# A change to a kernel

A Trainium2 kernel in Tile for eight cores. Each change is traced through the code before it is run; then its result is given, and at the end why.

## The inputs

From the reference program:

~~~python
kernel_name = 'mk_xattn_ffn_d1_seqx_r2_9a7529'
~~~

The reference program's inputs, by name, type and shape, before any split over the cores:

~~~text
x: bfloat16 [4, 1024, 512]
ctx_1024: bfloat16 [4, 1024, 512]
L0_ffn_weight: bfloat16 [512, 512]
~~~

## The kernel

This version passes the check below.

~~~python
import ml_dtypes
import numpy as np
import concourse.bass as bass
from concourse import mybir
from concourse.libnrt import logical_to_physical_core_id, get_dma_mask_from_physical, PhysicalAddress
BF = mybir.dt.bfloat16
F32 = mybir.dt.float32
ALU = mybir.AluOpType
ACTF = mybir.ActivationFunctionType
ET = mybir.EngineType
P = 128
D = 512
NJ = 4
OW = 64
LN_EPS = 1e-5
QOFF = 192.0
def input_shard_spec():
    return {
        "x": (("core_a", "core_b"), None, None),
        "ctx_1024": (("core_a", "core_b"), None, None),
        "L0_ffn_weight": (("core_a", "core_b", "hbm"), None),
    }
def _tables():
    h = np.array([[1.0]])
    while h.shape[0] < P:
        h = np.block([[h, h], [h, -h]])
    z = h.copy()
    z[:, 0] = 0.0
    return np.concatenate([z, h, z, -h, h, h, h, -h], 1).astype(ml_dtypes.bfloat16)
class _Chip:
    def __init__(self, arm):
        self.rank = arm.logical % 8
        self.base = arm.logical - self.rank
        self.arm = arm
    def to(self, rank):
        tgt = PhysicalAddress.from_phys(
            logical_to_physical_core_id(self.base + rank, self.arm.node_id_4), node_id=self.arm.node_id_4)
        return tgt, get_dma_mask_from_physical(self.arm.pa.phys, tgt.phys)
    def engines_from(self, rank):
        src = logical_to_physical_core_id(self.base + rank, self.arm.node_id_4)
        return bin(get_dma_mask_from_physical(src, self.arm.pa.phys)).count("1")
ARRIVE = [[(0, 2), (1,), (3,)], [(0,), (2,), (1,), (3,)], [(0,), (2,), (1,), (3,)], [(0,), (2,), (1,), (3,)]]
HALVED = (1, 2)
OWN = (0, 1, 2)
SHARERS = (1, 2, 2, 1)
DVE_KE = ()
DVE_Q = {(0, 0), (0, 1), (1, 0), (2, 0), (3, 0)}
DVE_XE = ()
ROTATE = (0, 1, 2)
ROTATE2 = (1, 2)
ORDER = """
KT0a KE0a LS0a LS0b LQ0 LR0 XQ0 KT0b KE0b LS1a Q0a Q0b KT1a KE1a LQ1 WABS SC0_0 XK1 LR1 XQ1 SM0_0 SC1_0 KT3a WT
SE1_0 Q1a XN1 KT2a KE2a XK2 AT0_0 X10 BF0 WY KE3a WC WS LS2a LQ2 AT1_0 SC1_2 SM1_2 SC2_0 LR2 WTR XK3 WE XT0 XE0
SE2_0 Q2a AT1_2 SC2_4 WX X11 LS3a SQ0 XN2 SD0 SM2_4 HD0 SQ1 SD1 MX0 LQ3 XQ2 QM0 AT2_0 QZ0 AT2_4 SC3_0 SE3_0 BF1 X12
SC3_6 LR3 BG1 XT1 QT0 Q3a SC3_4 RF0 XE1 HD1 BF2 BG2 QE0 FF0 RF1 OS0 SE3_4 XT2 AT3_0 SQ2 SD2 XN3 MX1 QM1 RF2 OUT0
SM3_6 SHIP0 QZ1 QT1 XE2 HD2 QE1 AT3_4 AT3_6 MX2 QM2 QZ2 FF1 XQ3 X13a XT3a XE3a X13b XT3b OS1 OUT1a SHIP1a XE3b OUT1b
QT2 QE2 SHIP1b HD3a HD3b MX3a SQ3 MX3b SD3 RF3 MF3 FF2 QM3 QZ3a QT3a OS2 OUT2a OUT2b QZ3b SHIP2a SHIP2b QE3a QT3b
FF3q FF3p QE3b FF3a OS3 OUT3a SHIP3a FF3b OUT3b SHIP3b
"""
def kernel(tc, ins, outs):
    nc = tc.nc
    x, ctx, w, out = ins["x"], ins["ctx_1024"], ins["L0_ffn_weight"], outs[0]
    h_dram = nc.inline_tensor(_tables(), name="hadamard_table")
    def par(eng):
        return eng.snap(eng.partition_id() % 2)
    with (
        tc.tile_pool(name="const", bufs=1) as const,
        tc.tile_pool(name="psT", bufs=2, space=bass.MemoryType.PSUM) as psT,
        tc.tile_pool(name="psS", bufs=2, space=bass.MemoryType.PSUM) as psS,
        tc.tile_pool(name="psA", bufs=2, space=bass.MemoryType.PSUM) as psA,
        tc.tile_pool(name="psH", bufs=1, space=bass.MemoryType.PSUM) as psH,
        tc.tile_pool(name="psO", bufs=1, space=bass.MemoryType.PSUM) as psO,
    ):
        def buf(name, *shape, dt=BF, p=P):
            return const.tile([p, *shape], dt, name=name)
        J = range(NJ)
        recv = buf("recv", NJ, 8, D)
        eye2 = buf("eye2", 2, 2, P)
        eye = eye2[:, 0, 0, :]
        tri = buf("tri", 2, P)
        mask = buf("mask", 2, P)
        hm = buf("hm", 2, 2, 2, P)
        zero = buf("zero", D)
        w_nat = buf("w_nat", D, p=OW)
        w_mine = buf("w_mine", 4, OW)
        wT = buf("wT", 8, 4, OW)
        KT = buf("KT", 2 * NJ, 4, P)
        Q = buf("Q", 2 * NJ, D)
        xs = [buf(f"xs{j}", 1 if j else 2, D) for j in J]
        ks = [buf(f"ks{j}", 1 if j else 2, D) for j in J]
        xq = [buf(f"xq{j}", D) for j in J]
        scT = [buf(f"scT{j}", 2 * j + 2, P) for j in J]
        x1 = [buf(f"x1{j}", D) for j in J]
        x1T = [buf(f"x1T{j}", 2, 2, P) for j in J]
        y = [buf(f"y{j}", D) for j in J]
        qT = [buf(f"qT{j}", 4, P) for j in J]
        junk = [buf(f"junk{j}", D) for j in J]
        epsc = buf("epsc", 3, dt=F32)
        warm = buf("warm", 1, dt=F32)
        def sm(nm, *shape):
            return [buf(f"{nm}{j}", *shape, dt=F32) for j in J]
        st, mv, rs, rr = sm("st", 2, 6), sm("mv", 2, 2), sm("rs", 2), sm("rr", 3, 2)
        nm, ss, fl, rf, mx, am, qm, osc = (sm(n, 1) for n in ("nm", "ss", "fl", "rf", "mx", "am", "qm", "osc"))
        with tc.collective(replica_groups=[list(range(8))], shared_outs=[recv[:], wT[:], KT[:], Q[:]], sems=6 + sum(len(g) for g in ARRIVE) + len(HALVED)) as cc, \
                tc.manual_schedule(engines={ET.PE, ET.Activation, ET.DVE, ET.Pool, ET.SP}):
            w_sem, sent, p_sems = cc.sems[0], cc.sems[1], cc.sems[2:6]
            out_sems, n = [], 6
            for j in J:
                out_sems.append({b: cc.sems[n + i] for i, g in enumerate(ARRIVE[j]) for b in g})
                n += len(ARRIVE[j])
            upper_sems = dict(zip(HALVED, cc.sems[n:]))
            def rows(t, j):
                return t[0, 256 * j:256 * j + 256, :].rearrange("(i q) d -> i q d", q=2)
            nc.vector.memset(zero[:], 0.0)
            def WU(n):
                pz = psS.tile([P, D], F32, name="ps")
                for _ in range(n):
                    nc.tensor.matmul(pz[:], zero[:, 0:P], zero[:], start=True, stop=True)
            WU(4)
            p_pe = par(nc.tensor)
            WU(1)
            nc.vector.memset(epsc[:, 0:1], LN_EPS)
            nc.vector.memset(epsc[:, 1:2], LN_EPS * D * 1e-10)
            nc.vector.memset(warm[:], 1.0)
            nc.scalar.activation(warm[:], warm[:], ACTF.Sqrt)
            for q in range(2):
                for t, src in ((xs, x), (ks, ctx)):
                    nc.sync.dma_start(out=t[0][:, q, :], in_=rows(src, 0)[:, q, :])
            p_act, p_sp = par(nc.scalar), par(nc.sync)
            for eng, p, load in ((nc.scalar, p_act, ((ks, ctx, 1), (xs, x, 1))),
                                 (nc.sync, p_sp, ((ks, ctx, 2), (xs, x, 2), (ks, ctx, 3), (xs, x, 3)))):
                for t, src, j in load:
                    eng.dma_start(out=t[j][:], in_=rows(src, j)[:, bass.ds(p, 1), :])
                    if eng is nc.scalar and t is xs:
                        eng.dma_start(out=w_nat[:], in_=w[:, :])
            nc.sync.dma_start(out=hm[:], in_=h_dram[:, :].rearrange("p (a b c f) -> p a b c f", a=2, b=2, c=2))
            nc.gpsimd.memset(eye2[:], 1.0)
            nc.gpsimd.memset(eye2[:, 1, 1, :], -1.0)
            nc.gpsimd.affine_select(eye2[:], eye2[:], [[0, 4], [1, P]], ALU.is_equal, 0.0, base=0, channel_multiplier=-1)
            nc.gpsimd.memset(tri[:], 1.0)
            nc.gpsimd.affine_select(tri[:], tri[:], [[1, 2], [1, P]], ALU.is_gt, 0.0, base=0, channel_multiplier=-1)
            p_pool = par(nc.gpsimd)
            own_pool = bass.ds(p_pool, 1)
            nc.gpsimd.tensor_copy(mask[:, 0, :], tri[:, 1, :])
            nc.gpsimd.tensor_copy(mask[:, 1:2, :], tri[:, own_pool, :])
            live, got = {}, {}
            u1 = {j: buf(f"u{j}", D) for j in ROTATE}
            u2 = {j: buf(f"v{j}", D) for j in ROTATE2}
            mx2 = buf("mx2", 2, dt=F32)
            ws = buf("ws", 4, dt=F32, p=OW)
            wabs, wa, wb, wq = (buf(n, D, p=OW) for n in ("wabs", "wa", "wb", "wq"))
            def WABS():
                nc.scalar.activation(wabs[:], w_nat[:], ACTF.Abs, accum_out=ws[:, 0:1])
            def WT():
                v = nc.vector
                v.tensor_scalar(ws[:, 0:1], ws[:, 0:1], 1.0 / D, 1e-5, ALU.mult, ALU.max)
                v.reciprocal(ws[:, 1:2], ws[:, 0:1])
                v.tensor_scalar(ws[:, 2:3], ws[:, 0:1], 1.0 / 7.0, None, ALU.mult)
                v.tensor_scalar(ws[:, 3:4], ws[:, 0:1], -QOFF / 7.0, None, ALU.mult)
            def WY():
                nc.scalar.activation(wa[:], w_nat[:], ACTF.Copy, bias=QOFF, scale=ws[:, 1:2])
            def WC():
                nc.vector.tensor_scalar(wb[:], wa[:], QOFF + 1.0, QOFF - 1.0, ALU.min, ALU.max)
            def WS():
                nc.scalar.activation(wq[:], wb[:], ACTF.Identity, bias=ws[:, 3:4], scale=ws[:, 2:3])
            def WTR():
                live["w"] = pw = psT.tile([P, 4, OW], BF, name="pT")
                for c in range(4):
                    nc.tensor.transpose(pw[:, c, :], wq[:, c * P:(c + 1) * P], eye[0:OW, 0:OW])
            def WE():
                nc.scalar.copy(w_mine[:], live["w"][:])
            def WX():
                for arm in tc.SwitchCoreId([ET.Pool], n=256):
                    chip = _Chip(arm)
                    free, sends = 0xFFFF, []
                    for r in sorted(range(8), key=lambda r: bin(chip.to(r)[1]).count("1")):
                        tgt, m = chip.to(r)
                        mine = [e for e in range(16) if (m & free) >> e & 1][:2]
                        assert len(mine) == 2
                        em = sum(1 << e for e in mine)
                        free &= ~em
                        sends.append(bass.RemoteDMATransfer(
                            dma_engine_mask=em, srcs=[w_mine[:]],
                            dsts=[bass.Dst(wT[:, chip.rank, :, :], rid=tgt.rid, pnc=tgt.pnc, write_sem=w_sem.sem)]))
                    cc.remote_dma_fused(sends, local_sem=sent)
                cc.wait_inc(w_sem, 16, acquire=[wT[:]])
            def KTt(j, q):
                live["kt", j, q] = pk = psT.tile([P, 4, P], BF, name="pT")
                for c in range(4):
                    nc.tensor.transpose(pk[:, c, :], ks[j][:, q, c * P:(c + 1) * P], eye)
            def KE(j, q):
                pk = live["kt", j, q]
                if (j, q) in DVE_KE:
                    nc.vector.tensor_copy(KT[:, 2 * j + q, :, :], pk[:])
                else:
                    nc.scalar.copy(KT[:, 2 * j + q, :, :], pk[:])
            def mine(j):
                return 1 if j else 2
            def sibling(t, j, sem, also=()):
                for arm in tc.SwitchCoreId([ET.Pool], n=256):
                    chip = _Chip(arm)
                    tgt, m = chip.to(chip.rank ^ 1)
                    assert bin(m).count("1") == chip.engines_from(chip.rank ^ 1) == 16
                    cc.remote_dma(t[:, 2 * j + 1], t[:, 2 * j], remote_sem=p_sems[sem], local_sem=sent,
                                  pid=tgt.pnc, routing_id=tgt.rid, dma_engine_mask=m)
                got.setdefault(sem, []).append(t[:, 2 * j + 1])
                if len(got[sem]) == SHARERS[sem]:
                    cc.wait_inc(p_sems[sem], 16 * len(got[sem]), acquire=got[sem])
            def XK(j):
                sibling(KT, j, j - 1)
            def XN(j):
                sibling(Q, j, j)
            def LS(j, q):
                nc.vector.bn_stats(st[j][:, q, :], xs[j][:, q, :])
                nc.vector.bn_aggr(mv[j][:, q, :], st[j][:, q, :])
            def LQ(j):
                nc.scalar.activation(rs[j][:, 0:mine(j)], mv[j][:, 0:mine(j), 1], ACTF.Sqrt, bias=epsc[:, 0:1])
            def LR(j):
                v = slice(0, mine(j))
                nc.vector.reciprocal(rr[j][:, 0, v], rs[j][:, v])
                nc.vector.scalar_tensor_tensor(rr[j][:, 1, v], mv[j][:, v, 0], -1.0, rr[j][:, 0, v], ALU.mult, ALU.mult)
            def QA(j, q):
                e = nc.vector if (j, q) in DVE_Q else nc.gpsimd
                e.tensor_scalar(Q[:, 2 * j + q, :], xs[j][:, q, :], rr[j][:, 0, q:q + 1], rr[j][:, 1, q:q + 1],
                                ALU.mult, ALU.add)
            def XQ(j):
                v, own = slice(0, mine(j)), slice(0, 1) if j else own_pool
                nc.gpsimd.tensor_scalar(rr[j][:, 2, v], rr[j][:, 0, v], 1.0, None, ALU.add)
                nc.gpsimd.tensor_scalar(xq[j][:].rearrange("p (o d) -> p o d", o=1), xs[j][:, own, :],
                                        rr[j][:, 2, own], rr[j][:, 1, own], ALU.mult, ALU.add)
                nc.gpsimd.tensor_scalar(nm[j][:], mv[j][:, own, 0], -1.0, None, ALU.mult)
            def group(j, g):
                return 2 if j < 2 or g >= 4 else 4
            def block(j, i):
                return (0, 1, 2, 4, 3, 5, 6, 7)[i] if j == 3 else i
            def SC(j, g):
                m = group(j, g)
                live["s", j, g] = ps = psS.tile([P, m, P], F32, name="ps")
                for k in range(m):
                    for c in range(4):
                        rhs = KT[:, 2 * j, c, :] if j else KT[:, 0:2, c, :][:, bass.ds(p_pe, 1), :]
                        nc.tensor.matmul(ps[:, k, :], KT[:, block(j, g + k), c, :], rhs, start=(c == 0), stop=(c == 3))
            def SE(j, g):
                m = group(j, g)
                nc.scalar.copy(scT[j][:, g:g + m, :], live["s", j, g][:])
            def SM(j, g):
                nc.vector.tensor_tensor(scT[j][:, g:g + 2, :], live["s", j, g][:], mask[:], ALU.mult)
            def AT(j, g):
                nb = 2 * j + 2
                if g == 0:
                    live["a", j] = psA.tile([P, D], F32, name="pa")
                for b in range(g, g + group(j, g)):
                    nc.tensor.matmul(live["a", j][:], scT[j][:, b, :], Q[:, block(j, b), :], start=(b == 0), stop=(b == nb - 1))
            def X1(j):
                nc.vector.tensor_tensor(x1[j][:], live["a", j][:], xq[j][:], ALU.add)
            def SQ(j):
                nc.scalar.activation(junk[j][:], x1[j][:], ACTF.Square, bias=nm[j][:], accum_out=ss[j][:])
            def SD(j):
                nc.scalar.activation(fl[j][:], ss[j][:], ACTF.Sqrt, bias=epsc[:, 1:2], scale=1e-10)
            def butterfly(dst, src, dim):
                v = [t[:].rearrange("p (a c f) -> p a c f", a=2, c=2) for t in (dst, src)]
                sel = (lambda t, i: t[:, i, :, :]) if dim == 0 else (lambda t, i: t[:, :, i, :])
                for i, op in enumerate((ALU.add, ALU.subtract)):
                    nc.gpsimd.tensor_tensor(sel(v[0], i), sel(v[1], 0), sel(v[1], 1), op)
            def BFLY(j):
                butterfly(u1[j], x1[j], 0)
            def BFLY2(j):
                butterfly(u2[j], u1[j], 1)
            def XT(j):
                if j in u1:
                    u = u2.get(j, u1[j])
                    live["xt", j] = pt = psT.tile([P, 2, 2, P], BF, name="pT")
                    for b in range(2):
                        for a in range(2):
                            c = 2 * a + b
                            nc.tensor.transpose(pt[:, b, a, :], u[:, c * P:(c + 1) * P], eye)
                    return
                live["xt", j] = pt = psT.tile([P, 2, 2, P], F32, name="pT")
                for b in range(2):
                    for a in range(2):
                        c = 2 * a + b
                        nc.tensor.matmul(pt[:, b, :, :], x1[j][:, c * P:(c + 1) * P], eye2[:, a, :, :],
                                         start=(a == 0), stop=(a == 1))
            def XE(j):
                nc.scalar.copy(x1T[j][:], live["xt", j][:])
            def HD(j):
                live["h", j] = ph = psH.tile([P, 2, 2, P], F32, name="ph")
                for a in range(2):
                    for b in range(2):
                        if j in u2:
                            nc.tensor.matmul(ph[:, a, b, :], x1T[j][:, b, a, :], hm[:, a, b if a else 0, b if not a else 0, :],
                                             start=True, stop=True)
                            continue
                        nc.tensor.matmul(ph[:, a, :, :], x1T[j][:, b, a, :], hm[:, a, b, :, :],
                                         start=(b == 0), stop=(b == 1))
            def MX(j):
                nc.vector.tensor_reduce(mx[j][:], live["h", j][:].rearrange("p a c f -> p (a c f)"),
                                        mybir.AxisListType.X, ALU.max, apply_absolute_value=True)
            def QM(j):
                nc.vector.tensor_scalar(am[j][:], mx[j][:], fl[j][:], 1.0 / 7.0, ALU.max, ALU.mult)
                nc.vector.reciprocal(qm[j][:], am[j][:])
            def RF(j):
                nc.vector.reciprocal(rf[j][:], fl[j][:])
            def QZ(j):
                nc.scalar.activation(y[j][:], live["h", j][:].rearrange("p a c f -> p (a c f)"), ACTF.Copy,
                                     bias=QOFF, scale=qm[j][:])
            def OS(j):
                nc.gpsimd.tensor_scalar(osc[j][:], am[j][:], rf[j][:], 7.0 * 1e-5, ALU.mult, ALU.mult)
            def QT(j):
                live["qt", j] = py = psT.tile([P, 4, P], BF, name="pT")
                for c in range(4):
                    nc.tensor.transpose(py[:, c, :], y[j][:, c * P:(c + 1) * P], eye)
            def QE(j):
                nc.vector.tensor_scalar(qT[j][:], live["qt", j][:], -QOFF, 7.0, ALU.add, ALU.min)
            def FF(j, lo, hi):
                live["o", j, lo] = po = psO.tile([P, hi - lo, OW], F32, name="po")
                for c in range(4):
                    nc.tensor.matmul(po[:], qT[j][:, c, :], wT[:, lo:hi, c, :], start=(c == 0), stop=(c == 3))
            def FFh(part):
                lo = 0 if part in "pa" else 4
                if part in "pq":
                    live["o", 3, lo] = (psS if lo else psO).tile([P, 4, OW], F32, name="ps" if lo else "po")
                for c in (0, 1) if part in "pq" else (2, 3):
                    nc.tensor.matmul(live["o", 3, lo][:], qT[3][:, c, :], wT[:, lo:lo + 4, c, :],
                                     start=(c == 0), stop=(c == 3))
            def X1h(j, b):
                v = lambda t: t.rearrange("p (a c f) -> p a c f", a=2, c=2)[:, :, b, :]
                nc.vector.tensor_tensor(v(x1[j][:]), v(live["a", j][:]), v(xq[j][:]), ALU.add)
            def XTh(j, b):
                live["xt", j, b] = pt = psT.tile([P, 2, P], F32, name="pT")
                for a in range(2):
                    c = 2 * a + b
                    nc.tensor.matmul(pt[:], x1[j][:, c * P:(c + 1) * P], eye2[:, a, :, :], start=(a == 0), stop=(a == 1))
            def XEh(j, b):
                if b in DVE_XE:
                    nc.vector.tensor_copy(x1T[j][:, b, :, :], live["xt", j, b][:])
                else:
                    nc.scalar.copy(x1T[j][:, b, :, :], live["xt", j, b][:])
            def HDh(j, a):
                live["h", j, a] = ph = (psH, psS)[a].tile([P, 2, P], F32, name=("ph", "ps")[a])
                for b in range(2):
                    nc.tensor.matmul(ph[:], x1T[j][:, b, a, :], hm[:, a, b, :, :], start=(b == 0), stop=(b == 1))
            def MXh(j, a):
                nc.vector.tensor_reduce(mx2[:, a:a + 1], live["h", j, a][:].rearrange("p c f -> p (c f)"),
                                        mybir.AxisListType.X, ALU.max, apply_absolute_value=True)
            def MF3():
                nc.vector.tensor_scalar(mx[3][:], mx2[:, 0:1], fl[3][:], 1.0 / 7.0, ALU.max, ALU.mult)
            def QM3():
                nc.vector.tensor_scalar(am[3][:], mx2[:, 1:2], 1.0 / 7.0, mx[3][:], ALU.mult, ALU.max)
                nc.vector.reciprocal(qm[3][:], am[3][:])
            def QZh(j, a):
                ph = live["h", j, a][:].rearrange("p c f -> p (c f)")
                yh = y[j][:, 256 * a:256 * a + 256]
                if a:
                    nc.vector.tensor_scalar(yh, ph, qm[j][:], QOFF, ALU.mult, ALU.add)
                else:
                    nc.scalar.activation(yh, ph, ACTF.Copy, bias=QOFF, scale=qm[j][:])
            def QTh(j, a):
                live["qt", j, a] = py = psT.tile([P, 2, P], BF, name="pT")
                for c in range(2):
                    nc.tensor.transpose(py[:, c, :], y[j][:, (2 * a + c) * P:(2 * a + c + 1) * P], eye)
            def QEh(j, a):
                nc.vector.tensor_scalar(qT[j][:, 2 * a:2 * a + 2, :], live["qt", j, a][:], -QOFF, 7.0, ALU.add, ALU.min)
            def OUT(j, lo, hi):
                po = (live["o", j, lo][:] if j == 3 else live["o", j, 0][:, lo:hi, :]).rearrange("p r e -> p (r e)")
                s = slice(lo * OW, hi * OW)
                nc.vector.scalar_tensor_tensor(recv[:, j, 0, s], po, osc[j][:], x1[j][:, s], ALU.mult, ALU.add)
            own_slots = [w_mine[:]] + [t[:, 2 * j] for t in (KT, Q) for j in J[1:]]
            def SHIP(j, lo, hi):
                s = slice(lo * OW, hi * OW)
                for arm in tc.SwitchCoreId([ET.Pool], n=256):
                    chip = _Chip(arm)
                    if chip.rank == 0:
                        if j == 3 and lo:
                            cc.wait_inc(sent, 7 * 16, acquire_for_writing=own_slots, block_collective=True)
                        continue
                    tgt, m = chip.to(0)
                    second = j in HALVED and chip.rank == 5
                    cc.remote_dma(recv[:, j, chip.rank, s], recv[:, j, 0, s],
                                  remote_sem=upper_sems[j] if second else out_sems[j][chip.rank // 2], local_sem=sent,
                                  pid=tgt.pnc, routing_id=tgt.rid, dma_engine_mask=m)
                    if j == 3 and lo:
                        cc.wait_inc(sent, 7 * 16 + 7 * bin(m).count("1"), block_collective=True,
                                    acquire_for_writing=[recv[:, :, 0, :], *own_slots])
            def STORE():
                for arm in tc.SwitchCoreId([ET.Pool, ET.SP], n=256):
                    chip = _Chip(arm)
                    if chip.rank:
                        continue
                    inc = [chip.engines_from(r) if r else 0 for r in range(8)]
                    for j in J:
                        oj = out[:, 256 * j:256 * j + 256, :].rearrange("b (i q) d -> i b q d", q=2)
                        rj = recv[:, j, :, :].rearrange("p (b q) d -> p b q d", q=2)
                        if j in OWN:
                            nc.sync.dma_start(out=oj[:, 0, 0, :], in_=rj[:, 0, 0, :])
                        for g in ARRIVE[j]:
                            if j in HALVED and g == (2,):
                                for q in range(2):
                                    cc.wait_inc(upper_sems[j] if q else out_sems[j][2], 2 * inc[4 + q],
                                                acquire=[recv[:, j, 4 + q, :]])
                                    nc.sync.dma_start(out=oj[:, 2, q, :], in_=rj[:, 2, q, :])
                                continue
                            cc.wait_inc(out_sems[j][g[0]],
                                        (2 if j else 1) * sum(inc[2 * b] + inc[2 * b + 1] for b in g),
                                        acquire=[recv[:, j, max(1, 2 * b):2 * b + 2, :] for b in g])
                            for b in g:
                                q = slice(1, 2) if j in OWN and b == 0 else slice(0, 2)
                                nc.sync.dma_start(out=oj[:, b, q, :], in_=rj[:, b, q, :])
            q_of = {"a": 0, "b": 1}
            half = {"": (0, 8), "a": (0, 4), "b": (4, 8)}
            per_j = {"BF": BFLY, "BG": BFLY2, "LQ": LQ, "LR": LR, "XK": XK, "XN": XN, "XQ": XQ, "X1": X1, "SQ": SQ, "SD": SD, "XT": XT, "XE": XE, "HD": HD,
                     "MX": MX, "QM": QM, "RF": RF, "QZ": QZ, "OS": OS, "QT": QT, "QE": QE}
            per_q = {"KT": KTt, "KE": KE, "LS": LS, "Q": QA}
            per_g = {"SC": SC, "SE": SE, "SM": SM, "AT": AT}
            per_half = {"FF": FF, "OUT": OUT, "SHIP": SHIP}
            halves = {"X1": X1h, "XT": XTh, "XE": XEh, "HD": HDh, "MX": MXh, "QZ": QZh, "QT": QTh, "QE": QEh}
            last = {"MF": MF3, "QM": QM3}
            once = {"WABS": WABS, "WT": WT, "WY": WY, "WC": WC, "WS": WS, "WTR": WTR, "WE": WE, "WX": WX}
            for step in ORDER.split():
                if step[:2] == "WU":
                    WU(int(step[2:]))
                    continue
                if step in once:
                    once[step]()
                    continue
                k = next(i for i, c in enumerate(step) if c.isdigit() and not (step[:2] == "X1" and i == 1))
                op, j, rest = step[:k], int(step[k]), step[k + 1:]
                if step[:3] == "FF3":
                    FFh(rest)
                elif j == 3 and op in halves and rest:
                    halves[op](j, q_of[rest])
                elif j == 3 and op in last:
                    last[op]()
                elif op in per_j:
                    per_j[op](j)
                elif op in per_q:
                    per_q[op](j, q_of[rest])
                elif op in per_g:
                    per_g[op](j, int(rest[1:]))
                else:
                    per_half[op](j, *half[rest])
            STORE()
~~~

## The check

Each version is built for the chip and then run in the instruction-level simulator with its race detector on. The run must end, and the outputs must be finite and agree with the reference within bounds. A version can fail by a data race, a semaphore race, a deadlock, NaN or inf, wrong values, a read of memory that it has not written, or a refusal by the build. The simulator fills memory that was never written with NaN and refuses most reads of bytes that still belong to an earlier tile. Tile gives a tile its slot at its first write; tiles of one tag take their slots in the order in which the code first writes them, while other ready work may be reordered; a deadlock over slots is found when the kernel is built. The race detector takes semaphore waits and drains, with what follows from them, as order. Queue order serves between TensorE's matmuls and transposes, except in the row-tile case below; on another engine it does not order a compute instruction's write after an earlier compute instruction's read, whatever the distance. It also counts as data races, when nothing orders them, two engines on one PSUM bank and 32-partition quadrant, reads included; two matmuls from different row tiles of one tiling mode into one bank and quadrant; and two Pool instructions in which different Q7 cores both read or both write the same 16 partitions, the cores being counted from each operand's start partition. A wait on an engine's compute instruction covers its earlier compute instructions. Most reads of SBUF or PSUM bytes last written under another tensor's name are refused, padding included.

## Change 1, to the kernel above

~~~diff
--- before.py
+++ after.py
@@ -101,13 +101,15 @@
             return [buf(f"{nm}{j}", *shape, dt=F32) for j in J]
         st, mv, rs, rr = sm("st", 2, 6), sm("mv", 2, 2), sm("rs", 2), sm("rr", 3, 2)
         nm, ss, fl, rf, mx, am, qm, osc = (sm(n, 1) for n in ("nm", "ss", "fl", "rf", "mx", "am", "qm", "osc"))
-        with tc.collective(replica_groups=[list(range(8))], shared_outs=[recv[:], wT[:], KT[:], Q[:]], sems=6 + sum(len(g) for g in ARRIVE) + len(HALVED)) as cc, \
+        with tc.collective(replica_groups=[list(range(8))], shared_outs=[recv[:], wT[:], KT[:], Q[:]], sems=5 + sum(len(g) for g in ARRIVE) + len(HALVED)) as cc, \
                 tc.manual_schedule(engines={ET.PE, ET.Activation, ET.DVE, ET.Pool, ET.SP}):
             w_sem, sent, p_sems = cc.sems[0], cc.sems[1], cc.sems[2:6]
             out_sems, n = [], 6
             for j in J:
-                out_sems.append({b: cc.sems[n + i] for i, g in enumerate(ARRIVE[j]) for b in g})
-                n += len(ARRIVE[j])
+                gs = ARRIVE[j] if j else ARRIVE[j][:-1]
+                out_sems.append({b: cc.sems[n + i] for i, g in enumerate(gs) for b in g})
+                n += len(gs)
+            out_sems[0].update({b: p_sems[0] for b in ARRIVE[0][-1]})
             upper_sems = dict(zip(HALVED, cc.sems[n:]))
             def rows(t, j):
                 return t[0, 256 * j:256 * j + 256, :].rearrange("(i q) d -> i q d", q=2)
~~~

### Trace

1. The hunks, in order.
   - The `sems=` count goes from `6 + ...` to `5 + ...`.
   - In the `out_sems` loop, j=0 now takes only `ARRIVE[0][:-1]`, that is `(0, 2)` and `(1,)`, and advances `n` by 2.
   - A new line sets `out_sems[0]` for the members of `ARRIVE[0][-1] = (3,)` to `p_sems[0]`.
   - No buffer, PSUM bank, pool tag, tile shape or engine instruction changes.

2. Is the index space still covered? The old count is 6 + (3+4+4+4) + 2 = 23; the new one is 22.
   - `n` starts at 6. j=0 takes 6 and 7, j=1 takes 8..11, j=2 takes 12..15, j=3 takes 16..19, leaving `n` = 20.
   - `upper_sems = dict(zip(HALVED, cc.sems[n:]))` gets `sems[20:22]`, two entries for j=1 and j=2.
   - `out_sems[0]` is {0: s6, 2: s6, 1: s7, 3: s2}, so every `chip.rank // 2` has a key. The numbering fits exactly.

3. Who uses s2 = `p_sems[0]`? `XK(1)` calls `sibling(KT, j, j - 1)`, sem index 0. `SHARERS[0]` is 1, so one `cc.wait_inc(p_sems[sem], 16 * len(got[sem]), ...)` for 16 is issued on every core. The sibling posts 16, by `assert ... == 16`. `XN(1)` with `XK(2)` uses index 1, `XN(2)` with `XK(3)` index 2, and `XN(3)` index 3, so none of them touches s2.

4. New increments of s2: `SHIP(0, 0, 8)` on ranks 6 and 7 sends to rank 0 with `remote_sem=... out_sems[j][chip.rank // 2]`, key 3. `second` is false because j=0 is not in `HALVED`. Only rank 0's s2 has two kinds of increment from transfers: 16 from rank 1, then `inc[6] + inc[7]` from ranks 6 and 7. On ranks 1..7 the only transfer that posts to it is still the sibling's, with its 16.

5. Can rank 6 or 7 post before rank 0's first wait on s2 is met? That would release `KT[:, 3]` before it lands.
   - On rank 6, `SHIP0` reads `recv[:, 0, 0, :]`, written by `OUT0`, which reads `FF0`'s PSUM; `FF(0, 0, 8)` reads `wT[:, 0:8]`.
   - That is acquired by `cc.wait_inc(w_sem, 16, acquire=[wT[:]])`. Each of eight senders uses two engines (`assert len(mine) == 2`), so 16 needs all eight, rank 0 included.
   - Rank 0's share is sent by `WX`. In `ORDER`, `XK1` stands in the second line and `WX` in the fourth, both on Pool under a manual schedule.
   - With the wait of `XK1` on Pool, rank 0's order is: s2 wait, `WX` send, w_sem wait on rank 6, `FF0`, `OUT0`, `SHIP0`, increment of s2. The same chain holds for rank 7.
   - This is order through semaphore waits, not timing. It depends on `wait_inc` stalling Pool; its body is not printed. The Pool-only switch around the transfers and the `[ET.Pool, ET.SP]` switch in `STORE` fit that.

6. Does this add a deadlock? Rank 0's first s2 wait needs rank 1's `XK1`, which needs rank 1's own `KE1a`. No rank needs `SHIP0` of another before its own `XK1`, so no cycle appears.

7. The second wait on s2: `STORE`, j=0, group (3,) waits `(2 if j else 1) * sum(inc[6] + inc[7])`, with no 16 added. Does it count from zero or from the previous wait?
   - Read as an absolute threshold, the old 16 would count towards it, and the wait could pass 16 engine posts early. `recv[:, 0, 6:8, :]` would then be read before all the data landed.
   - Read as a further increment, or as a wait that consumes, it needs exactly the posts of ranks 6 and 7.
   - The name `wait_inc`, beside the absolute `wait_ge`, points to the further increment. In the old code each semaphore is waited on once per core, so nothing printed settles it. The `sent` waits in `SHIP` sit in separate arms, one per core, and fit either reading.

8. The Trainium skill's DMA page warns that two DMAs in flight on one semaphore can fill each other's count. Ranks 6 and 7 do share s2, but one wait takes their full sum, as it did on their old semaphore. Rank 1's transfer has fully landed before theirs can start, by step 5, so the hazard is absent if step 7's count is relative.

9. The remaining groups: `(0, 2)` on s6 and `(1,)` on s7 keep their sums; j=1..3 shift by one index uniformly, at sender and waiter alike.

10. Weighing: numbering is exact, and the riskiest new sharing is s2 on rank 0. It is closed by `cc.wait_inc(w_sem, 16, acquire=[wT[:]])`, which puts the late posts behind the first wait. What stays open is whether `wait_inc` counts relatively; if it does not, `recv[:, 0, 6:8, :]` can be read before all the data landed. The forecast is a pass, with that doubt.

Verdict before the run: it passes the check (chance of passing: 64 in 100).

### Result

The version passed the check.

## Why change 1 passed

A near version deadlocked:

~~~text
concourse.bass_interp.DeadlockException: Deadlock detected!
 Core 0 deadlocked waiting for Sem96 (barrier_Pool_Activation_PE_DVE_SP_gather), sem=3 is_ge 4 in instruction I-15821
 Core 0 deadlocked waiting for Sem97 (barrier_Pool_Activation_PE_DVE_SP_release), sem=0 is_ge 1 in instruction I-15813
~~~

From that version to this one:

~~~diff
--- before.py
+++ after.py
@@ -404,6 +404,5 @@
                                 continue
                             cc.wait_inc(out_sems[j][g[0]],
-                                        (2 if j else 1) * sum(inc[2 * b] + inc[2 * b + 1] for b in g)
-                                        + (16 if out_sems[j][g[0]] is p_sems[0] else 0),
+                                        (2 if j else 1) * sum(inc[2 * b] + inc[2 * b + 1] for b in g),
                                         acquire=[recv[:, j, max(1, 2 * b):2 * b + 2, :] for b in g])
                             for b in g:
~~~

Sharing `p_sems[0]` puts two kinds of increment on rank 0: 16 from rank 1's `XK(1)`, later those of ranks 6 and 7 from `SHIP(0)`. It holds for two reasons.

Order: here a `wait_inc` without `block_collective=True` executes nothing and holds no engine, so the first reader of `KT[:, 3]` waits, which is `SC1_2` on PE. In `ORDER`, `WTR` follows it on PE, `WE` copies that result into `w_mine`, and `WX` sends it. Ranks 6 and 7 need rank 0's share for `cc.wait_inc(w_sem, 16, acquire=[wT[:]])`; then come `FF0`, `OUT0` and `SHIP0`. So their posts follow rank 0's first wait.

Count: `wait_inc` says that the semaphore will gain a count, so `sum(inc[2 * b] + inc[2 * b + 1] for b in g)` adds to the 16 already announced. The near version added `(16 if out_sems[j][g[0]] is p_sems[0] else 0)`, announcing 32 plus the sum while only 16 plus the sum arrive. The message fits: on core 0, whose arm alone runs these stores, the barrier's gather stays at `sem=3 is_ge 4`. The engine that never arrives is likely SP, which stores `recv[:, 0, 6:8, :]`; the message does not name it. The run on a chip: not run.

The trace in hindsight. The forecast was right, but its main order argument had a wrong cause.

Step 5 rests on "the wait of `XK1` on Pool" and "`wait_inc` stalling Pool": the call executes nothing here and Pool is not held. The wait falls on PE at `SC1_2`, before `WTR`, `WE` and `WX`. Its `w_sem` link from rank 0 to ranks 6 and 7 is sound.

Step 10 rests on step 5, and step 8's conclusion holds through the PE chain instead.

Step 7 guessed a relative count from a name; the near version's deadlock settles that doubt. The count of 22 semaphores in step 2 recounts correctly.

To carry over. When one semaphore is given to a second `cc.wait_inc`, add each announcement as a gain, and trace the later senders back to the engine that really performs the first wait: without `block_collective=True`, usually the first reader of its `acquire=` buffer.
